# A change to a kernel

A Trainium2 kernel in raw Bass. Each change is traced through the code before it is run; then its result is given, and at the end why.

## The inputs

The reference program's inputs, by name, type and shape:

~~~text
x: float32 [3125, 128]
src: int32 [100000]
dst: int32 [100000]
edge_attr_32: float32 [100000, 32]
edge_type_8: int32 [100000]
edge_weight: float32 [100000]
L0_gnn_weight: float32 [128, 128]
L0_gnn_bias: float32 [128]
L0_gnn_bn_gamma: float32 [128]
L0_gnn_bn_beta: float32 [128]
L1_gnn_weight: float32 [8, 128, 128]
L2_gnn_att: float32 [8, 32]
L3_gnn_Wq: float32 [128, 128]
L3_gnn_bq: float32 [128]
L3_gnn_Wk: float32 [128, 128]
L3_gnn_bk: float32 [128]
L3_gnn_Wv: float32 [128, 128]
L3_gnn_bv: float32 [128]
L3_gnn_We: float32 [32, 8]
L3_gnn_be: float32 [8]
L3_gnn_Wo: float32 [128, 128]
L3_gnn_bo: float32 [128]
~~~

## The kernel

This version passes the check below. Parts that the changes do not touch are left out, as marked.

~~~python
import concourse.bass as bass
from concourse import mybir
from contextlib import ExitStack
F32 = mybir.dt.float32
BF16 = mybir.dt.bfloat16
I32 = mybir.dt.int32
ALU = mybir.AluOpType
ACT = mybir.ActivationFunctionType
AXX = mybir.AxisListType.X
ENG = mybir.EngineType
P = 128
N = 3125
F = 128
E = 100000
EF = 32
NREL = 8
HEADS = 8
HD = F // HEADS
# ... lines 19 to 25 stand in the diff
NKEY = 64
PADKEY = NKEY * NKEY - 1
BODY = 16
QUAD = 4
HALF = 8
T = -(-(E // P + 1 + NB) // BODY) * BODY
# ... lines 32 to 37 left out
ATT = 16
ATT_BUFS = 5
ATT_STEPS = 2 * ATT_BUFS
ATT_ROUNDS = EC // ATT // ATT_STEPS
GROUPS = P * EC // P
# ... lines 43 to 50 left out
QUADS = SPAN // QUAD
DEEP = 4
ENDS = 6
# ... lines 54 to 60 stand in the diff
    ctx = ExitStack()
    with ctx:
        def sb(name, shape, dt=F32):
            return ctx.enter_context(nc.sbuf_tensor(name, shape, dt))
        def sem(name):
            return ctx.enter_context(nc.semaphore(name))
        def dram(name, shape, dt=F32):
            return nc.dram_tensor(name, shape, dt, kind="Internal").ap()
        rec = dram("rec", [P * EC, REC])
        rec2 = dram("rec2", [P * EC, REC])
# ... lines 71 to 76 left out
        work = sb("work", [P, T * REC])
        scores = sb("scores", [P, T * HEADS])
        flags = sb("flags", [P, CE + 2], BF16)
        X = sb("X", [P, NB, F])
# ... lines 81 to 86 left out
        maps = sb("maps", [P, T], I32)
        end_maps = sb("end_maps", [P, 2 * NH], I32)
        idx_a = sb("idx_a", [P, T + BODY], I32)
        idx_b = sb("idx_b", [P, T + BODY], I32)
        idx_ring = sb("idx_ring", [P, SPAN], I32)
        ident_w = sb("ident_w", [P, P + 2 * HEADS])
        node_no_i = sb("node_no_i", [P, 1], I32)
        node_no = sb("node_no", [P, 1])
        ones = sb("ones", [P, P])
        lower = sb("lower", [P, P])
        iota = sb("iota", [P, P])
        iota_i = sb("iota_i", [P, P], I32)
        thr = sb("thr", [P, NKEY])
        head_mask = sb("head_mask", [P, HEADS])
        att_col = sb("att_col", [P, 2])
# ... lines 102 to 109 stand in the diff
        wqkv = sb("wqkv", [P, 3, F])
        wo = sb("wo", [P, F])
        vecs = sb("vecs", [P, 7, F])
        hT = sb("hT", [P, 2, F])
        col = sb("col", [P, 8, NB])
        cum = sb("cum", [P, 2, 28])
        tot = sb("tot", [P, NKEY])
        totc = sb("totc", [P, NKEY])
        base = sb("base", [P, NKEY])
        below = sb("below", [NBX, 4])
        rounded = sb("rounded", [NBX, 3], I32)
        rounded_f = sb("rounded_f", [NBX, 3])
        n_tiles = sb("n_tiles", [NBX, 2])
        first_tile = sb("first_tile", [NBX, 2])
        end_tile = sb("end_tile", [NBX, 2])
        shift = sb("shift", [NBX, 1])
        bounds = sb("bounds", [NBX, 3])
        diag = sb("diag", [NBX, 3, NBX])
# ... lines 128 to 133 left out
        vio = sb("vio", [P, 4])
# ... lines 135 to 140 left out
        psA = ctx.enter_context(nc.psum_tensor("psA", [P, HALF, 256], F32))
        psT = ctx.enter_context(nc.psum_tensor("psT", [P, 2, QUAD, P], F32))
        psG = ctx.enter_context(nc.psum_tensor("psG", [P, 2, QUAD, P], F32))
        onehot_t = onehot[:, 2, :, :].rearrange("p (a b) c -> p a b c", b=QUAD)
        recs = work[:, 0:EC * REC].rearrange("p (c w) -> p c w", w=REC)
# ... lines 146 to 149 left out
        sc_t = scores[:, :].rearrange("p (t h) -> p t h", h=HEADS)
# ... lines 151 to 179 left out
        dst_i = scores[:, 0:EC].bitcast(I32)
        src_i = scores[:, EC:2 * EC].bitcast(I32)
        typ_i = scores[:, 2 * EC:3 * EC].bitcast(I32)
        w_in = scores[:, 3 * EC:4 * EC]
        key = scores[:, 4 * EC:5 * EC]
        hit = scores[:, 5 * EC:6 * EC]
        cnt = scores[:, 6 * EC:7 * EC]
        key_i = scores[:, 7 * EC:8 * EC].bitcast(I32)
        zeros = onehot[:, :, :, :].rearrange("p a b c -> p (a b c)")[:, 0:EC]
# ... lines 189 to 196 stand in the diff
        sort_rec = acc[:, :, :].rearrange("p b f -> p (b f)")[:, EC:EC + HALF * REC].rearrange(
            "p (c w) -> p c w", w=REC)
        dst_id = acc[:, :, :].rearrange("p b f -> p (b f)")[:, 0:T]
# ... lines 200 to 203 left out
        tile_no_i = tile_no.bitcast(I32)
        place_t = acc[:, :, :].rearrange("p b f -> p (b f)")[:, 3 * T:4 * T].bitcast(I32)
        place_t2 = idx_a[:, 0:T]
        def bc(ap, n):
            return ap.rearrange("p (k o) -> p k o", o=1).to_broadcast([ap.shape[0], ap.shape[1], n])
        def rep(ap, n):
            return ap.rearrange("p (o k) -> p o k", o=1).to_broadcast([ap.shape[0], n, ap.shape[1]])
        def blocks_of(engine, row, first, n):
            _, regs = nc.values_load_multi_w_load_instructions(
                maps[row:row + 1, bass.ds(first, n)], engines=[engine], min_val=0, max_val=NB,
                skip_runtime_bounds_check_because="the tile map points to blocks 0 to NB")
# ... lines 215 to 222 stand in the diff
        iota_set = sem("iota_set")
        dve_consts = sem("dve_consts")
        attr_in = [sem(f"attr_in{i}") for i in range(ATT_BUFS)]
# ... lines 226 to 245 left out
        gap_out = sem("gap_out")
        tail_out = sem("tail_out")
# ... lines 248 to 255 stand in the diff
        slot = [sem(f"slot{i}") for i in range(BODY)]
        quad_out = [sem(f"quad_out{i}") for i in range(QUADS)]
# ... lines 258 to 281 left out
        h_t = sem("h_t")
# ... lines 283 to 355 left out
        def span_sum(h, t, n):
            return {8: psA[:, 4 * (h % 2), :], 4: psA[:, 4 * (h % 2) + 2 * (t // 4 % 2), :],
                    2: psT[:, t // 2 % 2, :, :].rearrange("p a b -> p (a b)"),
                    1: psG[:, t % 2, :, :].rearrange("p a b -> p (a b)")}[n]
        def field_out(copy, engine, i):
            engine.wait_ge(group_t, i + 1)
            k = min(P, T - (i // 4) * P)
            ts = slice((i // 4) * P, (i // 4) * P + k)
# ... lines 364 to 368 left out
            else:
                h = 4 * (i % 4 - 2)
                ins = copy(sc_t[:, ts, h:h + 4].rearrange("p t h -> p h t"), ps)
            ins.then_inc(field_copy[i % 2], 1)
        def pout(b):
# ... lines 374 to 386 stand in the diff
            with sp.Fori(0, EC // ATT // ATT_BUFS - 1) as g:
                for i in range(ATT_BUFS):
                    sp.wait_ge(attr_t, g * ATT_BUFS + (i + 1))
                    sp.dma_start(attr[0:EP, i, :, :],
                                 attr_d[:, bass.ds(g * (ATT_BUFS * ATT) + (i + ATT_BUFS) * ATT, ATT), :])\
                        .then_inc(attr_in[i], 16)
            sp.wait_ge(recs_set, 1)
            sp.dma_start(rec.rearrange("(p c) w -> p (c w)", c=EC), work[:, 0:EC * REC]).then_inc(rec_out, 16)
# ... lines 395 to 397 left out
            with sp.If(unsorted):
                sp.wait_ge(so_pass, 1)
                sp.dma_start(work[:, 0:EC * REC], rec2.rearrange("(p c) w -> p (c w)", c=EC)).then_inc(so_in, 16)
# ... lines 401 to 407 stand in the diff
                sp.dma_start(msg_seq[:, h, :, :].rearrange("p s w -> p (s w)"),
                             msgs_p[:, bass.ds(first * MSG, HALF * MSG)]).then_inc(msg_in[h], 16)
# ... lines 410 to 412 left out
            with sp.Fori(0, ROUNDS - 1) as g:
# ... lines 414 to 421 left out
            def write_back(n, rows):
                g0 = at_slot[f"{n}a"]
                with sp.Fori(0, BODIES) as g:
                    for k in range(4):
                        for j in range(QUAD):
                            sp.wait_ge(slot[4 * k + j], g * 16 + (g0 + 16))
                        sp.dma_start(rows_seq[:, bass.ds(g * (BODY * F) + 4 * k * F, QUAD * F)]
                                     .rearrange("p (s w) -> p s w", w=F), rows(k)).then_inc(wb[k], 16)
# ... lines 430 to 461 left out
            sp.dma_start(out[(NB - 1) * P:N, :], X[0:NLAST, NB - 1, :]).then_inc(out_done, 16)
            sp.wait_ge(out_done, 32)
        @block.gpsimd
        def _(pool):
            def weigh(n):
                pool.wait_ge(ring_free, n - 1)
                with pool.Fori(0, ROUNDS) as g:
                    for h in range(RING):
# ... lines 470 to 473 left out
                        nc.gpsimd.tensor_tensor(
                            wgt_ring[:, h, :, 0:F].rearrange("p s (h d) -> p s h d", d=HD),
                            seq_ring[:, h, :, :].rearrange("p s (h d) -> p s h d", d=HD),
                            ex.rearrange("p s (h o) -> p s h o", o=1).to_broadcast([P, HALF, HEADS, HD]),
                            ALU.mult).then_inc(wgt_rdy, 1)
# ... lines 479 to 481 left out
            nc.gpsimd.iota(iota_i[:], pattern=[[1, P]], base=0, channel_multiplier=0).then_inc(iota_set, 1)
            nc.gpsimd.iota(node_no_i[:], pattern=[[1, 1]], base=0, channel_multiplier=1).then_inc(iota_set, 1)
            nc.gpsimd.iota(tile_no_i, pattern=[[1, T]], base=0, channel_multiplier=0).then_inc(iota_set, 1)
            pool.wait_ge(iota_set, 6)
            nc.gpsimd.affine_select(out=ident_w[:], in_=ident_w[:], compare_op=ALU.not_equal, fill=1.0,
                                    base=HEADS, pattern=[[-1, P + 2 * HEADS]], channel_multiplier=1)\
                .then_inc(iota_set, 1)
            nc.gpsimd.affine_select(out=lower[:], in_=lower[:], compare_op=ALU.is_gt, fill=0.0, base=0,
                                    pattern=[[1, P]], channel_multiplier=-1).then_inc(iota_set, 1)
            nc.gpsimd.affine_select(out=head_mask[:], in_=head_mask[:], compare_op=ALU.is_ge, fill=0.0, base=0,
                                    pattern=[[-HD, HEADS]], channel_multiplier=1).then_inc(iota_set, 1)
            pool.wait_ge(iota_set, 9)
            nc.gpsimd.affine_select(out=head_mask[:], in_=head_mask[:], compare_op=ALU.is_ge, fill=0.0,
# ... lines 495 to 515 stand in the diff
                nc.gpsimd.indirect_dma_start(
                    msgs, bass.IndirectOffsetOnAxis(ap=gap_i[:, 0, b:b + 1], axis=0),
                    bn[:, :, :].rearrange("p a f -> p (a f)")[:, 0:MSG], None,
# ... lines 519 to 521 left out
            with pool.If(unsorted):
                pool.wait_ge(rec_out, 16)
                for n, target in enumerate((rec2, rec)):
                    pool.wait_ge(so_place, n + 1)
                    c0, s0 = n * 2 * (EC // HALF), n * 16 * HALF * (EC // HALF)
                    with pool.Fori(0, EC // HALF) as g:
                        nc.gpsimd.tensor_copy(sort_rec, recs[:, bass.ds(g * HALF, HALF), :]).then_inc(so_copy, 1)
                        nc.gpsimd.tensor_copy(idx_ring[:, 0:HALF], place_i[:, bass.ds(g * HALF, HALF)])\
# ... lines 530 to 576 left out
            for n, ph, table, ring in ((2, "2a", gat_table, gat_ring), (3, "3a", kv_table, kv_ring)):
# ... lines 578 to 581 left out
                with pool.Fori(0, BODIES) as g:
# ... lines 583 to 588 left out
                                ring[:, s, :], None, table,
                                bass.IndirectOffsetOnAxis(ap=idx_ring[:, s:s + 1], axis=0)).then_inc(slot[s], 16)
                if n > 1:
# ... lines 592 to 621 stand in the diff
                    nc.scalar.activation(H2[:, nodes_part(i), :], H[:, nodes_part(i), :], ACT.Square)\
                        .then_inc(squared, 1)
            def std(n):
# ... lines 625 to 627 left out
            def transpose_out(n, b):
                act.wait_ge(h_t, n * NB + b + 1)
                nc.scalar.activation(hT[:, b % 2, :], psT[:, b % 2, 0, :], ACT.Copy).then_inc(h_t_sb, 1)
            def onehots_out(ph, g, k):
                act.wait_ge(tr_done, g * 4 + (at_turn[ph] + k + 1))
                nc.scalar.activation(onehot_t[:, k % 2, :, :], psT[:, k % 2, :, :], ACT.Copy).then_inc(oht_rdy, 1)
            def indices(idx, first, s):
                nc.scalar.activation(idx_ring[:, s:s + QUAD], idx[:, bass.ds(first, QUAD)], ACT.Copy)\
                    .then_inc(idx_rdy, 1)
            def feed_deep():
                for k in range(QUADS):
                    indices(idx_b, 4 * k, 4 * k)
                with act.Fori(0, ROUNDS - 1) as g:
# ... lines 641 to 658 left out
            def exps_behind(n):
                act.wait_ge(ring_free, n - 1)
                with act.Fori(0, ROUNDS) as g:
                    for h in range(RING):
                        act.wait_ge(agg, g * SPAN + (at_agg[f"{n}b"] + (h + 1 - RING) * HALF))
                        nc.scalar.activation(wgt_ring[:, h, :, F:F + HEADS],
# ... lines 665 to 670 stand in the diff
                    transpose_out(0, b + 1)
                act.wait_ge(h_mm, b + 1)
                nc.scalar.activation(nodes[:, b, :], pout(b)[:, 0:F], ACT.Copy).then_inc(h_out, 1)
            act.wait_ge(work_zero, 1)
            def attr_out(g, i):
                act.wait_ge(attr_t, g * ATT_STEPS + (i + 1))
                if not isinstance(g, int) or i >= 2:
                    act.wait_ge(attr_mm, g * ATT_STEPS + (i - 1))
                nc.scalar.activation(onehot_t[:, i % 2, :, 0:EP], psT[:, i % 2, :, 0:EP], ACT.Copy)\
# ... lines 680 to 687 stand in the diff
            biases_out(ATT_ROUNDS - 1, ATT_STEPS - 1)
            for i in range(1, 4 * TC, 2):
                field_out(nc.scalar.copy, act, i)
            with act.Fori(0, BODIES) as g:
                for k in range(DEEP):
                    act.wait_ge(tr_done, g * DEEP + (k + 1))
                    nc.scalar.activation(onehot_tq[:, k, :, :], ps_turn[k], ACT.Copy).then_inc(oht_rdy, 1)
# ... lines 695 to 699 left out
            for b in range(NB):
# ... lines 701 to 705 left out
                nc.scalar.activation(rel_stage[:, b % 2, 0:512], pout(b)[:, 0:512], ACT.Copy)\
# ... lines 707 to 723 left out
        def _(pe):
            def node_products(n, weights):
                pe.wait_ge(h_rdy, n + 1)
                nc.tensor.transpose(psT[:, 0, 0, :], H[:, 0, :], ident).then_inc(h_t, 1)
                for b in range(NB):
                    if b + 1 < NB:
                        nc.tensor.transpose(psT[:, (b + 1) % 2, 0, :], H[:, b + 1, :], ident).then_inc(h_t, 1)
# ... lines 731 to 782 left out
            def weighted_sums(n):
                with pe.Fori(0, ROUNDS) as g:
# ... lines 785 to 791 left out
            def carries(d):
                pe.wait_ge(edge_in, 2 * d + 3)
                nc.tensor.matmul(psG[0:1, 0, 0, :], MAXS[:, CE - 1:CE] if d % 2 == 0 else MAXS[:, 0:1], ident,
                                 start=True, stop=True).then_inc(edge_mm, 1)
                pe.wait_ge(edge_in, 2 * d + 4)
                sh = 0 if d % 2 == 0 else 2 * HEADS
                nc.tensor.matmul(psG[:, 1, 0, 0:1], carried[0:1, sh:sh + P], ones[0:1, 0:1],
# ... lines 799 to 805 stand in the diff
                for j in range(QUAD):
                    ins = nc.tensor.transpose(
                        psT[:, i % 2, j, 0:EP],
                        attr[0:EP, i % ATT_BUFS, 4 * j:4 * j + 4, :].rearrange("p c f -> p (c f)"),
                        ident[0:EP, 0:EP])
# ... lines 811 to 823 stand in the diff
            for m in range(2):
                for i in range(2):
                    nc.tensor.matmul(base_ps[0:NBX, 2, 2 * m + i:2 * m + i + 1], cum[:, m, i:i + NBX],
                                     ones[:, 0:1], start=True, stop=True)
            nc.tensor.matmul(base_ps[:, 1, 0:2], ones[:], vio[:, 2:4], start=True, stop=True).then_inc(base_mm, 1)
            pe.wait_ge(map_col, 1)
            nc.tensor.matmul(base_ps[0:NBX, 2, 0:2], lower[0:NBX, 0:NBX], n_tiles[:], start=True, stop=True)\
# ... lines 831 to 833 left out
            nc.tensor.matmul(base_ps[:, 0, 0:NB], ones[0:NBX, :], diag[:, 0, 0:NB], start=False, stop=True)
            nc.tensor.matmul(base_ps[:, 1, 0:2 * NBX], ones[0:NBX, :],
                             diag[:, 1:3, :].rearrange("p a b -> p (a b)"), start=True, stop=True).then_inc(base_mm, 1)
            attr_rounds(pe, 2, ATT_ROUNDS, attr_transposes, bias_products)
            bias_products(ATT_ROUNDS - 1, ATT_STEPS - 1)
# ... lines 839 to 861 left out
            for i in range(4 * TC):
# ... lines 863 to 867 left out
                rows = group_rows[c].rearrange("p (e w) -> p e w", w=REC)
# ... lines 869 to 884 left out
            with pe.Fori(0, BODIES) as g:
                regs = blocks_of(ENG.PE, 0, g * BODY, BODY)
                for k in range(DEEP):
                    turn(g * DEEP + (k + 2), k + 2)
                    pe.wait_ge(oht_rdy, g * DEEP + (k + 1))
                    for j in range(QUAD):
                        ins = nc.tensor.matmul(ps_got[k][:, j, :], onehot_tq[:, k, j, :],
                                               nodes[:, bass.ds(regs[QUAD * k + j], 1), :], start=True, stop=True)
                    ins.then_inc(got, 1)
            pe.wait_ge(edge_in, 2)
            nc.tensor.matmul(psG[0:1, 0, 0, :], chunk_ends[:, 2:3], ident, start=True, stop=True)
            nc.tensor.matmul(psG[0:1, 0, 1, :], chunk_ends[:, 3:4], ident, start=True, stop=True).then_inc(edge_mm, 1)
            with pe.Fori(0, ROUNDS) as g:
# ... lines 898 to 902 left out
            for i, src in enumerate((H, H2)):
                if i == 0:
                    pe.wait_ge(bn_in, 1)
                for b in range(NB):
                    if i == 1 and b in (0, nodes_part(1).start):
                        pe.wait_ge(squared, squares_at["bn"] + (1 if b == 0 else 2))
                    k = NLAST if b == NB - 1 else P
# ... lines 910 to 915 stand in the diff
                    pe.wait_ge(oh_rdy, g * QUADS + (at_oh["1"] + k + 1))
                    pe.wait_ge(quad_in[k], g * (16 * QUAD) + 16 * QUAD)
# ... lines 918 to 923 left out
            fetch("2a", lambda r: s_dst[:, bass.ds(r, 1), :], HEADS)
# ... lines 925 to 929 left out
            node_products(3, [wqkv[:, :, :]])
            fetch("3a", lambda r: nodes[:, bass.ds(r, 1), :], F)
# ... lines 932 to 938 left out
        def _(dve):
            V = nc.vector
            sc = scores[:, :].rearrange("p (c j h) -> p c j h", c=CH, h=HEADS)
            def drain():
                dve.drain()
            def one_hots(first, k):
                V.tensor_tensor(onehot[:, k % 2, 0:QUAD, :], rep(iota[:, :], QUAD),
                                bc(dst_local[:, bass.ds(first, QUAD)], P), ALU.is_equal).then_inc(oh_rdy, 1)
            def one_hots_deep(first, k):
                V.tensor_tensor(onehot_q[:, k % DEEP, :, :], rep(iota[:, :], QUAD),
                                bc(dst_local[:, bass.ds(first, QUAD)], P), ALU.is_equal).then_inc(oh_rdy, 1)
# ... lines 950 to 970 left out
            def layernorm(n):
# ... lines 972 to 983 left out
                V.tensor_scalar(col[:, 3, :], col[:, 2, :], 1.0 / F, LN_EPS, ALU.mult, ALU.add).then_inc(ln_var, 1)
# ... lines 985 to 987 left out
                V.scalar_tensor_tensor(H, H, 0.0, bc(col[:, 5, :], F), ALU.max, ALU.mult).then_inc(h_rdy, 1)
# ... lines 989 to 1026 left out
            def weighted(n):
                ph = f"{n}b"
                def prepare(g, h):
                    b, first = h % AHEAD, g * SPAN + h * HALF
                    V.tensor_tensor(onehot[:, b, :, :], rep(iota[:, :], HALF),
                                    bc(dst_local[:, bass.ds(first, HALF)], P), ALU.is_equal).then_inc(oh_rdy, 1)
                dve.wait_ge(oh_rdy, at_oh[ph])
                block_sums(ph, 0, F + HEADS, prepare)
            def shares(eps_op):
# ... lines 1036 to 1039 left out
                drain()
                V.tensor_tensor(H.rearrange("p b (h d) -> p b h d", d=HD),
                                acc[:, 0:NB, 0:F].rearrange("p b (h d) -> p b h d", d=HD),
# ... lines 1043 to 1054 stand in the diff
            V.memset(zeros, 0.0)
            V.memset(place, 0.0)
            V.memset(vio[:], 0.0)
# ... lines 1058 to 1061 left out
            V.tensor_copy(iota[:], iota_i[:])
            V.tensor_copy(map_rhs, tile_no_i)
            drain()
# ... lines 1065 to 1093 stand in the diff
            V.tensor_copy(key, key_i).then_inc(counts_set, 1)
            dve.wait_ge(base_mm, 1)
            V.tensor_scalar(flag[:, 0:1], base_ps[:, 1, 0:1], 0.5, None, ALU.is_gt)
            V.tensor_copy(below[:], base_ps[0:NBX, 2, 0:4])
# ... lines 1098 to 1125 left out
            V.scalar_tensor_tensor(end_tile[:], ident[0:NBX, NB:NB + 1].to_broadcast([NBX, 2]), 1e6, end_tile[:],
                                   ALU.mult, ALU.add).then_inc(map_col, 1)
# ... lines 1128 to 1140 left out
            V.scalar_tensor_tensor(gap[:, 0, :], gap[:, 2, :], float(T), gap[:, 3, :], ALU.mult, ALU.add)
            drain()
            V.scalar_tensor_tensor(gap[:, 0, :], gap[:, 0, :], -float(PLACES), gap[:, 1, :], ALU.add, ALU.mult)
            drain()
            V.tensor_scalar(gap_i[:, 0, :], gap[:, 0, :], float(PLACES), None, ALU.add).then_inc(gap_set, 1)
            def places(n):
                with dve.Fori(0, n) as b:
                    V.tensor_scalar(hit, key, iota[:, bass.ds(b, 1)], None, ALU.is_equal)
                    drain()
                    V.tensor_tensor_scan(cnt, hit, zeros, base[:, bass.ds(b, 1)], ALU.add, ALU.add)
                    drain()
                    V.tensor_tensor(cnt, cnt, hit, ALU.mult)
                    drain()
                    V.tensor_tensor(place, place, cnt, ALU.add)
# ... lines 1155 to 1182 stand in the diff
            with dve.If(unsorted):
                dve.wait_ge(rec_out, 16)
                for n in range(2):
                    if n:
                        dve.wait_ge(so_in, 16)
                    V.tensor_copy(dst_i, recs[:, :, D_])
                    V.memset(place, 0.0)
                    drain()
                    if n:
                        V.tensor_scalar(key_i, dst_i, 6, None, ALU.arith_shift_right)
                    else:
                        V.tensor_scalar(key_i, dst_i, NKEY - 1, None, ALU.bitwise_and)
                    drain()
                    V.tensor_copy(key, key_i)
                    drain()
                    with dve.Fori(0, NKEY) as b:
                        V.tensor_scalar(hit, key, iota[:, bass.ds(b, 1)], 0.0, ALU.is_equal, ALU.add,
                                        accum_out=tot[:, bass.ds(b, 1)])
                        drain()
                    V.tensor_tensor_scan(totc[:], tot[:], zeros[:, 0:NKEY], 0.0, ALU.add, ALU.add)
# ... lines 1203 to 1205 left out
                    V.tensor_scalar(base[:], psG[:, 1, 0, 0:NKEY], -1.0, None, ALU.add)
                    drain()
                    places(NKEY)
                    V.tensor_copy(place_i, place).then_inc(so_place, 1)
# ... lines 1210 to 1215 stand in the diff
            for m in range(2):
                V.tensor_scalar(map_tmp[0:NBX, :], tile_no[0:NBX, :], first_tile[:, m:m + 1], None, ALU.is_ge)
                V.tensor_scalar(map_tmp2[0:NBX, :], tile_no[0:NBX, :], end_tile[:, m:m + 1], None, ALU.is_lt)
                drain()
                V.tensor_tensor(map_tmp[0:NBX, :], map_tmp[0:NBX, :], map_tmp2[0:NBX, :], ALU.mult)
                drain()
                V.tensor_scalar(map_rhs[0:NBX, :], map_tmp[0:NBX, :], node_no[0:NBX, :], None, ALU.mult)\
                    .then_inc(map_col, 1)
                dve.wait_ge(map_mm, 2 + m)
                if m == 0:
                    for c in range(TC):
                        k = min(P, T - c * P)
                        V.scalar_tensor_tensor(group_f[0:k, c:c + 1], node_no[0:k, :], float(c * P),
                                               psG[0:k, 1, 3, c:c + 1], ALU.add, ALU.add)
# ... lines 1230 to 1233 left out
                    V.tensor_copy(vio[:, 1:2], zeros[:, 0:1]).then_inc(map_set, 1)
# ... lines 1235 to 1270 left out
            V.tensor_scalar(idx_a[:, 0:T], fields[:, 0, :], float(PLACES), None, ALU.add).then_inc(tiles_set, 1)
            V.tensor_copy(by_chunk, dst_id.rearrange("p (c j o) -> p c j o", c=CH, o=1)
                          .to_broadcast([P, CH, CT, HEADS])).then_inc(mv_rdy, 1)
# ... lines 1274 to 1278 left out
            V.tensor_tensor(flags[:, 0:1], chunk_ends[:, 0:1], psG[:, 0, 0, 0:1], ALU.not_equal)
            V.tensor_tensor(flags[:, CE:CE + 1], chunk_ends[:, 1:2], psG[:, 0, 0, 1:2], ALU.not_equal)
# ... lines 1281 to 1283 left out
            def messages(g):
                for k in range(QUADS):
# ... lines 1286 to 1289 left out
                    V.tensor_tensor(msg_ring[:, 4 * k:4 * k + 4, 0:F], ps_got[k % DEEP],
                                    bc(weight[:, bass.ds(g * SPAN + 4 * k, QUAD)], F), ALU.mult)
                    V.tensor_copy(msg_ring[:, 4 * k:4 * k + 4, F], src_f[:, bass.ds(g * SPAN + 4 * k, QUAD)])
                    V.tensor_copy(idx_ring[:, 4 * k:4 * k + 4], idx_a[:, bass.ds(g * SPAN + 4 * k, QUAD)])\
                        .then_inc(quad_rdy, 1)
# ... lines 1295 to 1300 stand in the diff
            V.tensor_reduce(chunk_ends[:, 2:3], flags[:, 0:CE], AXX, ALU.min)
            V.tensor_reduce(chunk_ends[:, 3:4], flags[:, 1:CE + 1], AXX, ALU.min).then_inc(edge_in, 1)
            dve.wait_ge(edge_mm, 2)
            V.tensor_copy(link[0:1, :, :], psG[0:1, 0, 0:2, :])
# ... lines 1305 to 1307 left out
            def prepare(g, h):
                b, first = h % AHEAD, g * SPAN + h * HALF
                dve.wait_ge(msg_in[h % RING], g * 16 + 16 * (h // RING + 1))
                V.tensor_tensor(src_local[:, b * HALF:(b + 1) * HALF], msg_seq[:, h % RING, :, F],
                                block_lo[:, bass.ds(first, HALF)], ALU.subtract).then_inc(src_sub, 1)
                dve.wait_ge(src_sub, g * RING + (h + 1))
                V.tensor_tensor(onehot[:, b, :, :], rep(iota[:, :], HALF),
                                bc(src_local[:, b * HALF:(b + 1) * HALF], P), ALU.is_equal).then_inc(oh_rdy, 1)
            dve.wait_ge(oh_rdy, at_oh["0b"])
            block_sums("0b", 32, F, prepare)
            V.tensor_tensor(H, acc[:, 0:NB, 0:F], rep(vecs[:, 0, :], NB), ALU.add).then_inc(bn_in, 1)
# ... lines 1319 to 1326 left out
            V.tensor_scalar(bn[:, 1, :], psG[:, 0, 0, :], 1.0 / N, LN_EPS, ALU.mult, ALU.add).then_inc(bn_var, 1)
# ... lines 1328 to 1356 left out
            V.tensor_tensor(X[:, :, :], X[:, :, :], acc[:, 0:NB, 0:F], ALU.add).then_inc(acc_used, 1)
# ... lines 1358 to 1365 left out
            with dve.Fori(0, BODIES) as g:
                for k in range(4):
# ... lines 1368 to 1377 left out
                    V.scalar_tensor_tensor(sc_t[:, bass.ds(g * BODY + 4 * k, QUAD), :], sums, 0.2, sums,
                                           ALU.mult, ALU.max).then_inc(quad_rdy, 1)
# ... lines 1380 to 1389 left out
            V.tensor_copy(carry[:, 0:1], ones[:, 0:1]).then_inc(ring_free, 1)
# ... lines 1391 to 1406 left out
            with dve.Fori(0, BODIES) as g:
                for k in range(4):
# ... lines 1409 to 1415 left out
                    V.tensor_tensor(prod.rearrange("p (s w) -> p s w", w=F), psG[:, k % 2, :, :],
                                    kv_ring[:, 4 * k:4 * k + 4, 0:F], ALU.mult).then_inc(prod_rdy, 1)
# ... lines 1418 to 1422 left out
                    V.scalar_tensor_tensor(scores[:, at], raw, float(HD) ** -0.5, MAXS[:, at],
                                           ALU.mult, ALU.add).then_inc(quad_rdy, 1)
# ... lines 1425 to 1434 left out
            V.tensor_copy(carry[:, 0:1], ones[:, 0:1]).then_inc(ring_free, 1)
# ... lines 1436 to 1438 left out
            V.tensor_tensor(X[:, :, :], X[:, :, :], rep(vecs[:, 6, :], NB), ALU.add).then_inc(h_rdy, 1)
# ... lines 1440 to 1458 left out
~~~

## The check

Each version is built for the chip and then run in the instruction-level simulator with its race detector on. The run must end, and the outputs must be finite and agree with the reference within bounds. A version can fail by a data race, a semaphore race, a deadlock, NaN or inf, wrong values, a read of memory that it has not written, or a refusal by the build. The simulator fills memory that was never written with NaN and refuses most reads of bytes that still belong to an earlier tile. The race detector takes semaphore waits and drains, with what follows from them, as order. Queue order serves between TensorE's matmuls and transposes, except in the row-tile case below; on another engine it does not order a compute instruction's write after an earlier compute instruction's read, whatever the distance. It also counts as data races, when nothing orders them, two engines on one PSUM bank and 32-partition quadrant, reads included; two matmuls from different row tiles of one tiling mode into one bank and quadrant; and two Pool instructions in which different Q7 cores both read or both write the same 16 partitions, the cores being counted from each operand's start partition. A wait on an engine's compute instruction covers its earlier compute instructions. Most reads of SBUF or PSUM bytes last written under another tensor's name are refused, padding included.

## Change 1, to the kernel above

~~~diff
--- before.py
+++ after.py
@@ -19,7 +19,9 @@
 NB = -(-N // P)
 NBX = NB + 1
 NLAST = N - (NB - 1) * P
+NLAST16 = 48
 EP = 125
+EP16 = 112
 EC = E // EP
 REC = 16
 D_, S_, T_, W_, POS_, EE_ = 0, 1, 2, 3, 4, 8
@@ -54,7 +56,8 @@
 AHEAD = 3
 ROUNDS = T // SPAN
 MG = -(-CT // QUAD)
-N_CONSTS = 6 + 7 + 2 * QUAD + 2 * HEADS
+N_FIRST = 1 + QUAD
+N_CONSTS = 5 + 7 + 1 + 2 * HEADS
 assert EP * EC == E and T % CH == 0 and EC % (2 * ATT * ATT_BUFS) == 0 and NB % 2 == 1 and T * REC * 4 <= 56 * 1024
 assert CE * CH == T * P and 2 * CE <= T * REC and ROUNDS * SPAN == T and RING % 2 == RING % AHEAD == 0
 def gnn(nc, a, out):
@@ -102,8 +105,7 @@
         att_blk = sb("att_blk", [P, 2 * HEADS])
         s_dst = sb("s_dst", [P, NBX, HEADS])
         we_blk = sb("we_blk", [P, QUAD * HEADS])
-        be_row = sb("be_row", [1, QUAD * HEADS])
-        be_step = sb("be_step", [1, ATT * HEADS])
+        be = sb("be", [P, HEADS])
         attr = sb("attr", [P, ATT_BUFS, ATT, EF])
         w0 = sb("w0", [P, F])
         w_rel = sb("w_rel", [P, NREL, F])
@@ -189,8 +191,7 @@
         place = onehot[:, :, :, :].rearrange("p a b c -> p (a b c)")[:, EC:2 * EC]
         flat_acc = acc[:, :, :].rearrange("p b f -> p (b f)")
         hits = hit, key_i.bitcast(F32)
-        ranks = cnt, flat_acc[:, T:T + EC]
-        picked = flat_acc[:, 0:EC], flat_acc[:, 3 * T:3 * T + EC]
+        ranks = [psA[:, 4 * i:4 * i + 4, :].rearrange("p a b -> p (a b)")[:, 0:EC] for i in range(2)]
         base_ps = psA[:, 2:4, :].rearrange("p a (b c) -> p (a b) c", c=P)
         ident = ident_w[:, HEADS:HEADS + P]
         place_i = acc[:, :, :].rearrange("p b f -> p (b f)")[:, 0:EC].bitcast(I32)
@@ -215,8 +216,11 @@
             return regs
         pads_set = sem("pads_set")
         edges_in = sem("edges_in")
+        first_in = sem("first_in")
         consts_in = sem("consts_in")
         x_in = sem("x_in")
+        nxt_in = sem("nxt_in")
+        rest_in = sem("rest_in")
         row_zero = sem("row_zero")
         work_zero = sem("work_zero")
         work_free = sem("work_free")
@@ -248,8 +252,7 @@
         group_in = [sem(f"group_in{i}") for i in range(TC)]
         group_t = sem("group_t")
         field_copy = [sem(f"field_copy{i}") for i in range(2)]
-        picked_set = sem("picked_set")
-        place_add = sem("place_add")
+        be_add = sem("be_add")
         bias_out = sem("bias_out")
         bias_in = sem("bias_in")
         tiles_set = sem("tiles_set")
@@ -374,13 +377,18 @@
             return psA[:, 4 * (b % 2):4 * (b % 2) + 4, :].rearrange("p a b -> p (a b)")
         @block.sync
         def _(sp):
+            def edge_rows(dst, name, done):
+                for rows in (slice(0, EP16), slice(EP16, EP)):
+                    sp.dma_start(dst[rows, :], a[name].rearrange("(p c) -> p c", c=EC)[rows, :]).then_inc(done, 16)
             sp.wait_ge(pads_set, 1)
-            for dst, name in ((dst_i, "dst"), (src_i, "src"), (typ_i, "edge_type_8")):
-                sp.dma_start(dst[0:EP, :], a[name].rearrange("(p c) -> p c", c=EC)).then_inc(edges_in, 16)
-            sp.dma_start(w_in[0:EP, :], a["edge_weight"].rearrange("(p c) -> p c", c=EC)).then_inc(edges_in, 16)
+            edge_rows(dst_i, "dst", edges_in)
+            edge_rows(src_i, "src", edges_in)
+            sp.wait_ge(pads_set, 3)
             with nc.allow_non_contiguous_dma("one element of each partition's successor"):
                 sp.dma_start(nxt[0:EP - 1, 0:1], a["dst"].rearrange("(p c) -> p c", c=EC)[1:EP, 0:1])\
-                    .then_inc(edges_in, 16)
+                    .then_inc(nxt_in, 16)
+            edge_rows(typ_i, "edge_type_8", rest_in)
+            edge_rows(w_in, "edge_weight", rest_in)
             attr_d = a["edge_attr_32"].rearrange("(p c) f -> p c f", c=EC)
             for i in range(ATT_BUFS):
                 sp.dma_start(attr[0:EP, i, :, :], attr_d[:, i * ATT:(i + 1) * ATT, :]).then_inc(attr_in[i], 16)
@@ -401,7 +409,7 @@
                 sp.wait_ge(so_pass, 2)
             with sp.Else():
                 sp.nop()
-            sp.wait_ge(tiles_set, 1)
+            sp.wait_ge(be_add, 1)
             sp.dma_start(bias_seq, scores[:, :]).then_inc(bias_out, 16)
             msgs_p = msgs.rearrange("(p t) w -> p (t w)", t=T)
             def load_half(first, h):
@@ -495,21 +503,13 @@
                                     base=HD - 1, pattern=[[HD, HEADS]], channel_multiplier=-1)\
                 .then_inc(iota_set, 1)
             nc.gpsimd.memset(bn[:, :, :], 0.0).then_inc(row_zero, 1)
+            pool.wait_ge(work_free, 1)
+            pool.wait_ge(h_t, NB)
+            nc.gpsimd.memset(recs[:, :, POS_ + 1:REC], 0.0).then_inc(work_zero, 1)
             pool.wait_ge(row_zero, 1)
+            pool.wait_ge(x_in, 48)
             pool.dma_start(msgs.rearrange("(p t) w -> p t w", t=T)[:, MG_T:T, :],
                            rep(bn[:, :, :].rearrange("p a f -> p (a f)")[:, 0:MSG], T - MG_T)).then_inc(tail_out, 16)
-            pool.wait_ge(work_free, 1)
-            pool.wait_ge(h_t, NB)
-            nc.gpsimd.memset(recs[:, :, POS_ + 1:EE_], 0.0).then_inc(work_zero, 1)
-            def add_picked(b, i):
-                pool.wait_ge(picked_set, b + 1)
-                if not (isinstance(b, int) and b == 0):
-                    pool.wait_ge(place_add, b)
-                nc.gpsimd.tensor_tensor(place, place, picked[i], ALU.add).then_inc(place_add, 1)
-            add_picked(0, 0)
-            with pool.Fori(0, NB // 2) as g:
-                for i in range(2):
-                    add_picked(g * 2 + (i + 1), 1 - i)
             pool.wait_ge(tail_out, 16)
             pool.wait_ge(gap_set, 1)
             for b in range(NB):
@@ -592,30 +592,30 @@
                     weigh(n)
         @block.scalar
         def _(act):
-            loads = []
-            def load(dst, src):
-                act.dma_start(dst, src).then_inc(consts_in, 16)
-                loads.append(dst)
             act.dma_start(X[:, 0:NB - 1, :], a["x"][0:(NB - 1) * P, :].rearrange("(b p) f -> p b f", p=P))\
                 .then_inc(x_in, 16)
             act.wait_ge(pads_set, 2)
-            act.dma_start(X[0:NLAST, NB - 1, :], a["x"][(NB - 1) * P:N, :]).then_inc(x_in, 16)
-            load(w0[:], a["L0_gnn_weight"])
-            load(w_rel[:], a["L1_gnn_weight"].rearrange("r i o -> i r o"))
-            for i, n in enumerate(("Wq", "Wk", "Wv")):
-                load(wqkv[:, i, :], a["L3_gnn_" + n])
-            load(wo[:], a["L3_gnn_Wo"])
-            for i, n in enumerate(("L0_gnn_bias", "L0_gnn_bn_gamma", "L0_gnn_bn_beta",
-                                   "L3_gnn_bq", "L3_gnn_bk", "L3_gnn_bv", "L3_gnn_bo")):
-                load(vecs[:, i, :], a[n].rearrange("(o n) -> o n", o=1).to_broadcast([P, F]))
+            for rows in (slice(0, NLAST16), slice(NLAST16, NLAST)):
+                act.dma_start(X[rows, NB - 1, :], a["x"][(NB - 1) * P:N, :][rows, :]).then_inc(x_in, 16)
+            act.dma_start(w0[:], a["L0_gnn_weight"]).then_inc(first_in, 16)
             for i in range(QUAD):
-                load(be_row[0:1, HEADS * i:HEADS * (i + 1)], a["L3_gnn_be"].rearrange("(o n) -> o n", o=1))
-                load(we_blk[EF * i:EF * (i + 1), HEADS * i:HEADS * (i + 1)], a["L3_gnn_We"])
-            for h in range(HEADS):
-                for i in range(2):
-                    load(att_col[HD * h:HD * (h + 1), i:i + 1],
-                         a["L2_gnn_att"][h, HD * i:HD * (i + 1)].rearrange("(n o) -> n o", o=1))
-            assert len(loads) == N_CONSTS
+                act.dma_start(we_blk[EF * i:EF * (i + 1), HEADS * i:HEADS * (i + 1)], a["L3_gnn_We"])\
+                    .then_inc(first_in, 16)
+            def load(dst, src):
+                act.dma_start(dst, src).then_inc(consts_in, 16)
+            def load_consts():
+                load(w_rel[:], a["L1_gnn_weight"].rearrange("r i o -> i r o"))
+                for i, n in enumerate(("Wq", "Wk", "Wv")):
+                    load(wqkv[:, i, :], a["L3_gnn_" + n])
+                load(wo[:], a["L3_gnn_Wo"])
+                for i, n in enumerate(("L0_gnn_bias", "L0_gnn_bn_gamma", "L0_gnn_bn_beta",
+                                       "L3_gnn_bq", "L3_gnn_bk", "L3_gnn_bv", "L3_gnn_bo")):
+                    load(vecs[:, i, :], a[n].rearrange("(o n) -> o n", o=1).to_broadcast([P, F]))
+                load(be[:], a["L3_gnn_be"].rearrange("(o n) -> o n", o=1).to_broadcast([P, HEADS]))
+                for h in range(HEADS):
+                    for i in range(2):
+                        load(att_col[HD * h:HD * (h + 1), i:i + 1],
+                             a["L2_gnn_att"][h, HD * i:HD * (i + 1)].rearrange("(n o) -> n o", o=1))
             def squares(at):
                 for i in range(2):
                     act.wait_ge(centred, at + i + 1)
@@ -665,6 +665,7 @@
                                              sc_t[:, bass.ds(g * SPAN + h * HALF, HALF), :], ACT.Copy)\
                             .then_inc(ex_rdy, 1)
             std(1)
+            load_consts()
             transpose_out(0, 0)
             for b in range(NB):
                 if b + 1 < NB:
@@ -680,8 +681,8 @@
                     .then_inc(attr_t_sb, 1)
             def biases_out(g, i):
                 act.wait_ge(attr_mm, g * ATT_STEPS + (i + 1))
-                nc.scalar.activation(recs[:, bass.ds(g * (ATT_STEPS * ATT) + i * ATT, ATT), EE_:EE_ + HEADS],
-                                     psG[:, i % 2, 0, :].rearrange("p (c h) -> p c h", h=HEADS), ACT.Copy)\
+                nc.scalar.activation(recs[0:EP, bass.ds(g * (ATT_STEPS * ATT) + i * ATT, ATT), EE_:EE_ + HEADS],
+                                     psG[0:EP, i % 2, 0, :].rearrange("p (c h) -> p c h", h=HEADS), ACT.Copy)\
                     .then_inc(bias_put, 1)
             attr_rounds(act, 0, 1, attr_out, biases_out)
             attr_rounds(act, 1, ATT_ROUNDS, attr_out, biases_out)
@@ -799,7 +800,7 @@
                                  start=True, stop=True).then_inc(edge_mm, 1)
             pe.wait_ge(iota_set, 10)
             pe.wait_ge(dve_consts, 1)
-            pe.wait_ge(consts_in, 16 * N_CONSTS)
+            pe.wait_ge(first_in, 16 * N_FIRST)
             node_products(0, [w0[:]])
             def attr_transposes(g, i):
                 pe.wait_ge(attr_in[i % ATT_BUFS], g * 32 + 16 * (1 + i // ATT_BUFS))
@@ -811,13 +812,11 @@
                 ins.then_inc(attr_t, 1)
             def bias_products(g, i):
                 pe.wait_ge(attr_t_sb, g * ATT_STEPS + (i + 1))
-                nc.tensor.matmul(psG[:, i % 2, 0, :], ones[0:1, :], be_step[0:1, :], start=True, stop=False)
                 for j in range(QUAD):
                     k = QUAD * HEADS
                     ins = nc.tensor.matmul(psG[0:EP, i % 2, 0, k * j:k * (j + 1)], onehot_t[:, i % 2, j, 0:EP],
-                                           we_blk[:], start=False, stop=(j == QUAD - 1))
+                                           we_blk[:], start=True, stop=True)
                 ins.then_inc(attr_mm, 1)
-            pe.wait_ge(dve_consts, 2)
             attr_rounds(pe, 0, 1, attr_transposes, bias_products)
             attr_rounds(pe, 1, 2, attr_transposes, bias_products)
             pe.wait_ge(counts_set, 1)
@@ -910,6 +909,7 @@
                     ins = nc.tensor.matmul(psG[:, 0, 0, :], ones[0:k, :], src[0:k, b, :],
                                            start=(b == 0), stop=(b == NB - 1))
                 ins.then_inc(bn_mm, 1)
+            pe.wait_ge(consts_in, 16 * N_CONSTS)
             node_products(1, [w_rel[:, 0:4, :], w_rel[:, 4:8, :]])
             with pe.Fori(0, ROUNDS) as g:
                 for k in range(QUADS):
@@ -1043,12 +1043,12 @@
                                 den.rearrange("p b (h o) -> p b h o", o=1).to_broadcast([P, NB, HEADS, HD]), ALU.mult)\
                     .then_inc(acc_used, 1)
             V.memset(dst_i, PADKEY)
-            V.memset(src_i, PADKEY)
+            V.memset(src_i, PADKEY).then_inc(pads_set, 1)
+            V.memset(X[:, NB - 1, :], 0.0)
+            V.memset(we_blk[:], 0.0).then_inc(pads_set, 1)
             V.memset(typ_i, 0)
             V.memset(nxt[:], PADKEY)
             V.memset(w_in, 0.0).then_inc(pads_set, 1)
-            V.memset(X[:, NB - 1, :], 0.0)
-            V.memset(we_blk[:], 0.0).then_inc(pads_set, 1)
             V.memset(ones[:], 1.0)
             V.memset(nodes[:, NB, :], 0.0)
             V.memset(s_dst[:, NB, :], 0.0)
@@ -1065,29 +1065,26 @@
             V.tensor_copy(tile_no, map_rhs)
             V.tensor_scalar(thr[:], iota[:, 0:NKEY], float(P), None, ALU.mult)
             V.tensor_copy(node_no[:], node_no_i[:]).then_inc(dve_consts, 1)
-            dve.wait_ge(x_in, 32)
+            dve.wait_ge(x_in, 48)
             layernorm(1)
             drain()
             V.tensor_tensor(X[:, :, :], X[:, :, :], H, ALU.add).then_inc(work_free, 1)
-            dve.wait_ge(consts_in, 16 * N_CONSTS)
-            V.tensor_copy(be_step[0:1, :].rearrange("o (n k) -> o n k", n=QUAD), rep(be_row[0:1, :], QUAD))\
-                .then_inc(dve_consts, 1)
-            dve.wait_ge(edges_in, 5 * 16)
+            dve.wait_ge(edges_in, 4 * 16)
+            dve.wait_ge(nxt_in, 16)
             V.tensor_tensor(hit[:, 0:EC - 1], dst_i[:, 0:EC - 1], dst_i[:, 1:EC], ALU.is_gt)
             V.tensor_tensor(vio[:, 1:2], dst_i[:, EC - 1:EC], nxt[:, 0:1], ALU.is_gt)
             drain()
             V.tensor_reduce(vio[:, 0:1], hit[:, 0:EC - 1], AXX, ALU.add)
-            drain()
-            V.tensor_tensor(vio[:, 2:3], vio[:, 0:1], vio[:, 1:2], ALU.add)
             V.tensor_copy(key, dst_i)
             V.tensor_copy(cnt, src_i)
             drain()
-            with dve.Fori(0, NBX + 1) as b:
-                V.tensor_scalar(hit, key, thr[:, bass.ds(b, 1)], 0.0, ALU.is_lt, ALU.add,
-                                accum_out=cum[:, 0, bass.ds(b, 1)])
-                V.tensor_scalar(key_i.bitcast(F32), cnt, thr[:, bass.ds(b, 1)], 0.0, ALU.is_lt, ALU.add,
-                                accum_out=cum[:, 1, bass.ds(b, 1)])
-                drain()
+            V.tensor_tensor(vio[:, 2:3], vio[:, 0:1], vio[:, 1:2], ALU.add)
+            for b in range(NBX + 1):
+                V.tensor_scalar(hits[0], key, thr[:, b:b + 1], 0.0, ALU.is_lt, ALU.add,
+                                accum_out=cum[:, 0, b:b + 1])
+                V.tensor_scalar(hits[1], cnt, thr[:, b:b + 1], 0.0, ALU.is_lt, ALU.add,
+                                accum_out=cum[:, 1, b:b + 1])
+            drain()
             V.tensor_tensor(tot[:, 0:NB], cum[:, 1, 1:NB + 1], cum[:, 1, 0:NB], ALU.subtract)
             V.tensor_scalar(key_i, src_i, 7, None, ALU.arith_shift_right)
             drain()
@@ -1155,28 +1152,20 @@
                     drain()
             V.tensor_scalar(hits[0], key, iota[:, 0:1], None, ALU.is_equal)
             drain()
-            def rank(b, i):
-                V.tensor_tensor_scan(ranks[i], hits[i], zeros, base[:, bass.ds(b, 1)], ALU.add, ALU.add)
-                if not (isinstance(b, int) and b == 0):
-                    dve.wait_ge(picked_set, b)
-                V.tensor_scalar(hits[1 - i], key, iota[:, bass.ds(b + 1, 1)], None, ALU.is_equal)
+            for b in range(NB):
+                V.tensor_tensor_scan(ranks[b % 2], hits[b % 2], zeros, base[:, b:b + 1], ALU.add, ALU.add)
+                if b + 1 < NB:
+                    V.tensor_scalar(hits[1 - b % 2], key, iota[:, b + 1:b + 2], None, ALU.is_equal)
                 drain()
-                if not isinstance(b, int) or b >= 2:
-                    dve.wait_ge(place_add, b - 1)
-                V.tensor_tensor(picked[i], ranks[i], hits[i], ALU.mult).then_inc(picked_set, 1)
-            rank(0, 0)
-            rank(1, 1)
-            with dve.Fori(1, (NB - 1) // 2) as g:
-                for i in range(2):
-                    rank(g * 2 + i, i)
-            rank(NB - 1, 0)
+                V.copy_predicated(place, hits[b % 2].bitcast(I32), ranks[b % 2])
+            drain()
             dve.wait_ge(work_zero, 1)
             V.tensor_copy(recs[:, :, D_], dst_i)
             V.tensor_copy(recs[:, :, S_], src_i)
+            dve.wait_ge(rest_in, 4 * 16)
             V.tensor_copy(recs[:, :, T_], typ_i)
             V.tensor_copy(recs[:, :, W_], w_in)
             dve.wait_ge(bias_put, EC // ATT)
-            dve.wait_ge(place_add, NB)
             V.tensor_copy(recs[:, :, POS_], place).then_inc(recs_set, 1)
             V.tensor_copy(vio[:, 0:1], zeros[:, 0:1]).then_inc(flag_set, 1)
             unsorted = dve.value_load(flag[0:1, 0:1], min_val=0, max_val=1)
@@ -1210,6 +1199,7 @@
                 dve.wait_ge(so_pass, 2)
             with dve.Else():
                 dve.nop()
+            dve.wait_ge(consts_in, 16 * N_CONSTS)
             V.tensor_scalar(att_blk[:, 0:HEADS], head_mask[:], att_col[:, 0:1], None, ALU.mult)
             V.tensor_scalar(att_blk[:, HEADS:2 * HEADS], head_mask[:], att_col[:, 1:2], None, ALU.mult)
             drain()
@@ -1295,6 +1285,7 @@
             messages(0)
             with dve.Fori(1, ROUNDS) as g:
                 messages(g)
+            V.tensor_tensor(sc_t, sc_t, rep(be[:], T), ALU.add).then_inc(be_add, 1)
             drain()
             V.tensor_scalar(flags[:, 0:CE + 1], flags[:, 0:CE + 1], -BIG, None, ALU.mult)
             drain()
~~~

### Trace

1. Hunks in order.
- `NLAST16 = 48`, `EP16 = 112` added; NB = 25, NBX = 26, NLAST = 53, EC = 800.
- `N_FIRST = 5`, `N_CONSTS = 29`.
- `be_row`, `be_step` replaced by `be` [128, 8].
- `picked` dropped; `ranks` moves to PSUM `psA`.
- Semaphores `first_in`, `nxt_in`, `rest_in`, `be_add` added; `picked_set`, `place_add` removed.
- SP: edge loads split in two row ranges, regated on `pads_set` 1 and 3.
- SP: store of `scores` waits on `be_add`.
- Pool: memset widened to record columns 5..15, `add_picked` removed, `x_in` wait added.
- ACT: X tail in two DMAs; `w0`, `we_blk` on `first_in`; the rest in `load_consts`, called after `std(1)`.
- ACT: `biases_out` limited to partitions 0:125.
- PE: first wait on `first_in`; seed matmul removed, products `start=True`; `consts_in` wait before `node_products(1)`.
- DVE: memsets reordered, counting loop unrolled without inner drain, rank loop with `copy_predicated`, new waits, `be` added to `sc_t`.

2. Counts. `first_in`: `w0` plus 4 blocks is 5 DMAs, 80. `consts_in`: 1 + 3 + 1 + 7 + 1 + 16 = 29, equal to `N_CONSTS`. `edges_in`: 4 DMAs, 64. `rest_in`: 4 DMAs, 64. `x_in`: 3 DMAs, 48 on DVE and Pool. `nxt_in`: 16. Every wait asks for the full total, so no partial set of increments meets it.

3. `pads_set`. Increment 1 follows `dst_i`, `src_i`; 2 follows `X[:, NB - 1, :]`, `we_blk`; 3 follows `typ_i`, `nxt`, `w_in`. SP waits 1 before dst and src, 3 before nxt, typ, w. ACT waits 2 before the X tail and `we_blk` loads. All increments come from DVE in order; each load follows its memset.

4. Readers of the constants. PE reads `w0`, `we_blk` after `pe.wait_ge(first_in, 16 * N_FIRST)`, and `w_rel`, `wqkv`, `wo` after the new `consts_in` wait. DVE reads `att_col`, `be`, `vecs` after its moved wait; the body of `layernorm(1)` is partly left out, and its printed lines use no `vecs`. Does `load_consts` block? It has no wait, and `att_col` has no printed memset. The removed `pe.wait_ge(dve_consts, 2)` leaves with its increment.

5. Bias matmuls. Four matmuls write columns 32j..32j+31 of `psG[0:EP, i % 2, 0]`, one bank per parity. The Trainium skill, PSUM — Partial Sum Buffer, states that `first_mm` clears bits, not data, so the four results survive. ACT reads only partitions 0:125, all written. Partitions 125..127 of record columns 8..15 now come from the Pool memset. Pool and ACT both write columns 8..15; `act.wait_ge(work_zero, 1)` precedes `attr_out` and `biases_out`, which orders them.

6. `ranks` in PSUM. `psA` holds 256 fp32 per row, so rows 0..3 are banks 0, 1 and rows 4..7 banks 2, 3. 800 fp32 is 3200 bytes: `ranks[0]` covers bytes 0..3199 (banks 0, 1), `ranks[1]` 4096..7295 (banks 2, 3). Writes are fp32. The scan's inputs are SBUF; `copy_predicated` has one PSUM input, which that page permits. `base_ps` is rows 2..3, bank 1, overlapping `ranks[0]`. PE's last printed write there increments `base_mm`; DVE's wait that covers it lies in left-out lines before the gap code. PE afterwards runs `attr_rounds` on `psT`, `psG` only. `pout` use from `node_products(0)` ends with ACT's copies, which precede ACT's attr rounds; whether DVE's scan inherits a wait covering ACT's last `pout` read passes through left-out lines.

7. Rank loop. b = 0: scan writes `ranks[0]` from `hits[0]`; `is_equal` writes `hits[1]`; drain; `copy_predicated` reads `hits[0]`, `ranks[0]`. b = 1: scan writes `ranks[1]`; then `V.tensor_scalar(hits[1 - b % 2], ...)` writes `hits[0]`. The reader of `hits[0]` is the `copy_predicated` of b = 0, two instructions earlier. Between them stand only the scan: no drain, no wait. The old code had `dve.wait_ge(picked_set, b)` exactly before this write, covering the `tensor_tensor` that read `hits[i]`; that wait was removed with `picked_set`. The check states that off TensorE queue order does not order a write after an earlier read at any distance. b = 12: writes `hits[1]` after the b = 11 copy read it, again undrained. b = 23 is the last such trip; b = 24 skips the write. `ranks[b % 2]` is safe: the drain of trip b − 1 lies between the copy of b − 2 and the scan of b. `place` copies are separated by drains too. The write to `hits` races with the read, on every schedule, from b = 1.

8. Counting loop, earlier in time. Trip 0 writes `hits[0]`, `hits[1]` and `cum` column 0; trip 1 writes both again with no drain; 27 trips, `thr` and `cum` indices up to 26 of 64 and 28. These are same-engine write-after-write pairs; the check names only write after read as unordered, so this is a possible race, not a certain one. The reduce reading `hit` is drained before trip 0, and `vio[:, 0:1]` is drained before its add.

9. `be` addition. DVE rewrites `sc_t`, which ACT and DVE filled in `field_out`; the `field_copy` waits are left out. SP's store waits on `be_add`. The sum reaches pad slots too; any effect on values lies after step 7. Formerly the store waited on `tiles_set`; `be_add` comes later on the same engine and covers it.

10. Pool order. The memset waits on `work_free` and `h_t` as before; the tail DMA follows `row_zero`. `x_in` reaches 48 independently of Pool, so no cycle. The removed `place_add` waits go with Pool's writes to `place`; the final drain orders `place` before its copy into `recs`.

11. Weighing. Counts agree, no deadlock appears, and the operands look legal, with a small chance that the build rejects the PSUM scan output or source. The certain fault is the undrained write of `hits` after `copy_predicated` reads it, at b = 1. The counting loop and the `psA` reuse could flag earlier, also as data races. The forecast is a data race.

Verdict before the run: it fails with a data race (chance of passing: 17 in 100).

### Result

The version failed with a data race.

~~~text
RaceCondition: Single-core race (core 0)
WRITE(scores) without proper synchronization with prior op WRITE(scores) which is DVE instruction #38, but this WRITE is only synchronized with DVE instructions through #36.
Prior Instruction I-7900 : DVE TensorScalarPtr out=[dt.float32@scores_set+4000:[[6528, 128], [1, 800]], dt.float32@cum_set:[[56, 128], [1, 1]]] in=[dt.float32@scores_set+3200:[[6528, 128], [1, 800]], dt.float32@thr_set:[[64, 128], [1, 1]], 0] op0=AluOpType.is_lt reverse0=False op1=AluOpType.add reverse1=False apply_transpose=False is_tensor_scalar_addr=False is_scalar_tensor_tensor=False is_tensor_tensor_scan=False negate_second_output=False 
Current Instruction I-7902 : DVE TensorScalarPtr out=[dt.float32@scores_set+4000:[[6528, 128], [1, 800]], dt.float32@cum_set+1:[[56, 128], [1, 1]]] in=[dt.float32@scores_set+3200:[[6528, 128], [1, 800]], dt.float32@thr_set+1:[[64, 128], [1, 1]], 0] op0=AluOpType.is_lt reverse0=False op1=AluOpType.add reverse1=False apply_transpose=False is_tensor_scalar_addr=False is_scalar_tensor_tensor=False is_tensor_tensor_scan=False negate_second_output=False 
~~~

## Trying a fix

Step 8 found it. I-7900 is trip 0's write of hits[1] (scores+4000), I-7902 trip 1's, with cum+1; DVE #38 is covered only through #36. Each trip needs its drain. Step 7's undrained hits reuse is the same slip and gets one after copy_predicated.

~~~diff
--- before.py
+++ after.py
@@ -1085,5 +1085,5 @@
                 V.tensor_scalar(hits[1], cnt, thr[:, b:b + 1], 0.0, ALU.is_lt, ALU.add,
                                 accum_out=cum[:, 1, b:b + 1])
-            drain()
+                drain()
             V.tensor_tensor(tot[:, 0:NB], cum[:, 1, 1:NB + 1], cum[:, 1, 0:NB], ALU.subtract)
             V.tensor_scalar(key_i, src_i, 7, None, ALU.arith_shift_right)
@@ -1159,5 +1159,5 @@
                 drain()
                 V.copy_predicated(place, hits[b % 2].bitcast(I32), ranks[b % 2])
-            drain()
+                drain()
             dve.wait_ge(work_zero, 1)
             V.tensor_copy(recs[:, :, D_], dst_i)
~~~

Every counting trip now ends drained, so both hits buffers are settled before their next write, and the rank loop drains after its reader. The last trip's drain replaces the one that stood behind each loop. No semaphore count or space changes. What remains is what the first race hid: the PSUM ranks against left-out uses of psA, the be addition with its later store, and the moved loads. Passing is more likely than not. Chance of passing: 76 in 100.

The patched version passed the check.

The run confirms that the patched version passes in the simulator; it was not run on a chip. The drains cure the fault but give up the counting loop's drain-free trips and add a second drain to each rank trip. The cause's "hits[1] (scores+4000)" is false: 5 * 800 = 4000 is `hit`, `hits[0]`; `hits[1]` starts at 5600. "DVE #38 is covered only through #36" is also wrong: DVE #38 is the earlier write, and it is the later write, I-7902, that is synchronized only through #36. "Each trip needs its drain" is too strong, as a wait or distinct buffers also serve. The rank hunk, not run alone, is unproven.

## Why change 1 failed

The deciding rule comes from the message: on DVE, a write after a write needs a drain or a wait too, even where both instructions stand in the same queue. In the passing kernel, `drain()` stood inside `dve.Fori(0, NBX + 1)`. The change moved it behind the unrolled loop, so trip 1 writes `hits[0]` again with nothing that orders it after trip 0's write.

The racing bytes are throwaway: of what the loop writes, the printed lines use only the `accum_out` columns of `cum`. By those lines, this pair would not harm a chip's result and only the checker objects (not run on a chip).

The trace in hindsight. The trace ranked the wrong fault first. Step 8 located the real pair but called it "a possible race, not a certain one"; the run reported it, ahead of the rank loop. Step 11 inherited that ranking. Step 7's fault was never reached by a run, and no run tested it alone; the patched version lacks it. Steps 4, 6 and 9 rested in part on left-out lines; the patched version keeps `ranks` in `psA`, the moved loads and the `be` addition, and its pass settles those doubts for the simulator only.

To carry over. When a change lifts a `drain()` or a wait out of a DVE loop, unrolled or not, check every buffer that successive trips write, throwaway outputs beside an `accum_out` included: this race detector reports a DVE write after a DVE write of the same bytes when neither a drain nor a wait orders them. Rank such faults by program order.
